# A change to a kernel

A Trainium2 kernel in raw Bass. Each change is traced through the code before it is run; then its result is given, and at the end why.

## The inputs

From the reference program:

~~~python
kernel_name = 'mk_conv_seq_d4_conv_nhwc384_r4_611aa4'
~~~

The reference program's inputs, by name, type and shape:

~~~text
x: float32 [4, 32, 32, 96]
L0_conv_sin: float32 [32, 32, 8]
L0_conv_cos: float32 [32, 32, 8]
L0_conv_mask: float32 [12, 1024, 1024]
L0_conv_pos_w: float32 [3, 3, 1, 96]
L0_conv_pos_b: float32 [96]
L0_conv_ln1_g: float32 [96]
L0_conv_ln1_b: float32 [96]
L0_conv_q_w: float32 [96, 96]
L0_conv_q_b: float32 [96]
L0_conv_k_w: float32 [96, 96]
L0_conv_k_b: float32 [96]
L0_conv_v_w: float32 [96, 96]
L0_conv_v_b: float32 [96]
L0_conv_lepe_w: float32 [5, 5, 1, 96]
L0_conv_lepe_b: float32 [96]
L0_conv_out_w: float32 [96, 96]
L0_conv_out_b: float32 [96]
L0_conv_ln2_g: float32 [96]
L0_conv_ln2_b: float32 [96]
L0_conv_fc1_w: float32 [96, 384]
L0_conv_fc1_b: float32 [384]
L0_conv_fc2_w: float32 [384, 96]
L0_conv_fc2_b: float32 [96]
L0_conv_dw_w: float32 [3, 3, 1, 384]
L0_conv_dw_b: float32 [384]
L1_conv_ln_g: float32 [96]
L1_conv_ln_b: float32 [96]
L1_conv_w_in: float32 [384, 96]
L1_conv_w_out: float32 [96, 192]
L1_conv_f_wih_fw: float32 [288, 192]
L1_conv_f_whh_fw: float32 [288, 96]
L1_conv_f_bih_fw: float32 [288]
L1_conv_f_bhh_fw: float32 [288]
L1_conv_f_wih_rv: float32 [288, 192]
L1_conv_f_whh_rv: float32 [288, 96]
L1_conv_f_bih_rv: float32 [288]
L1_conv_f_bhh_rv: float32 [288]
L1_conv_b_wih_fw: float32 [288, 192]
L1_conv_b_whh_fw: float32 [288, 96]
L1_conv_b_bih_fw: float32 [288]
L1_conv_b_bhh_fw: float32 [288]
L1_conv_b_wih_rv: float32 [288, 192]
L1_conv_b_whh_rv: float32 [288, 96]
L1_conv_b_bih_rv: float32 [288]
L1_conv_b_bhh_rv: float32 [288]
L2_conv_n1_g: float32 [96]
L2_conv_n1_b: float32 [96]
L2_conv_w_in: float32 [96, 192]
L2_conv_b_in: float32 [192]
L2_conv_k_conv: float32 [3, 3, 1, 192]
L2_conv_on_g: float32 [192]
L2_conv_on_b: float32 [192]
L2_conv_w_out: float32 [192, 96]
L2_conv_b_out: float32 [96]
L2_conv_n2_g: float32 [96]
L2_conv_n2_b: float32 [96]
L2_conv_w1: float32 [96, 384]
L2_conv_b1: float32 [384]
L2_conv_w2: float32 [384, 96]
L2_conv_b2: float32 [96]
L3_conv_n1_g: float32 [96]
L3_conv_n1_b: float32 [96]
L3_conv_w_in: float32 [96, 192]
L3_conv_b_in: float32 [192]
L3_conv_k_conv: float32 [3, 3, 1, 192]
L3_conv_on_g: float32 [192]
L3_conv_on_b: float32 [192]
L3_conv_w_out: float32 [192, 96]
L3_conv_b_out: float32 [96]
L3_conv_n2_g: float32 [96]
L3_conv_n2_b: float32 [96]
L3_conv_w1: float32 [96, 384]
L3_conv_b1: float32 [384]
L3_conv_w2: float32 [384, 96]
L3_conv_b2: float32 [96]
~~~

## The kernel

This version passes the check below. Parts that the changes do not touch are left out, as marked.

~~~python
import concourse.bass as bass
from concourse import mybir
from concourse.alu_op_type import AluOpType as ALU
from contextlib import ExitStack, contextmanager
F = mybir.dt.float32
BF = mybir.dt.bfloat16
H16 = mybir.dt.float16
ACT = mybir.ActivationFunctionType
AX = mybir.AxisListType
NB = 4
HH = 32
L = HH * HH
N = NB * L
C = 96
NH = 12
HD = C // NH
FFN = 4 * C
FT = FFN // 128
BANK = 512
def cols(b):
    return slice(b * L, (b + 1) * L)
RETIRED = []
@contextmanager
def semaphore(nc, name):
    handle = nc.alloc_semaphore(name=name)
    yield handle
    RETIRED.append(handle)
def recycle(nc):
    if RETIRED:
        nc.clear_and_free_semaphores(list(RETIRED))
        nc.all_engine_barrier()
        RETIRED.clear()
# ... lines 33 to 37 left out
        def _(sp):
            for dst, src in pairs[0::2]:
                sp.dma_start(dst, src).then_inc(sp_loaded, 16)
            sp.wait_ge(sp_loaded, 16 * len(pairs[0::2]))
        @block.scalar
        def _(act):
            for dst, src in pairs[1::2]:
                act.dma_start(dst, src).then_inc(act_loaded, 16)
            if pairs[1::2]:
                act.wait_ge(act_loaded, 16 * len(pairs[1::2]))
# ... lines 48 to 50 left out
        def _(po):
            for t in tensors[0::2]:
                po.memset(t, 0.0)
        @block.vector
        def _(ve):
            for t in tensors[1::2]:
                ve.memset(t, 0.0)
def border(padded, width):
    _, _, rows, columns = padded.shape
    inner = slice(width, rows - width)
    return [padded[:, :, 0:width, :], padded[:, :, rows - width:rows, :],
            padded[:, :, inner, 0:width], padded[:, :, inner, columns - width:columns]]
def layernorm(nc, tag, srcs, dsts, gains, biases, means, eps):
    n = len(srcs)
    average, collect, spread = means
    tiles = N // BANK
    with ExitStack() as ctx:
        sem = lambda name: ctx.enter_context(semaphore(nc, f"{tag}_{name}"))
        squares = [ctx.enter_context(nc.sbuf_tensor(f"{tag}_squares{h}", [C, 2, L], F)) for h in range(n)]
        deviation = ctx.enter_context(nc.sbuf_tensor(f"{tag}_deviation", [tiles, BANK], F))
        inverse = ctx.enter_context(nc.sbuf_tensor(f"{tag}_inverse", [C, BANK], F))
        mean = [ctx.enter_context(nc.psum_tensor(f"{tag}_mean{i}", [C, L], F)) for i in range(2)]
        var = ctx.enter_context(nc.psum_tensor(f"{tag}_var", [tiles, BANK], F))
        mean_ok, centered, squared, squares_used, dev_ok, inv_ok, spread_ok, scaled, done = map(
            sem, ("mean", "centered", "squared", "squares_used", "dev", "inv", "spread", "scaled", "done"))
        cleared = sem("cleared")
        block = ctx.enter_context(nc.Block())
        @block.gpsimd
        def _(po):
            po.memset(inverse[:, :], 0.0).then_inc(cleared, 1)
# ... lines 81 to 139 left out
    ring = 4
    with ExitStack() as ctx:
        product = [ctx.enter_context(nc.psum_tensor(f"{tag}_product{k}", [128, L], F)) for k in range(ring)]
        ready = ctx.enter_context(semaphore(nc, f"{tag}_ready"))
        taken = ctx.enter_context(semaphore(nc, f"{tag}_taken"))
        block = ctx.enter_context(nc.Block())
# ... lines 146 to 167 left out
    own, shared = work[:len(work) - on_tensor], work[len(work) - on_tensor:]
# ... lines 169 to 172 left out
        sem = lambda name: ctx.enter_context(semaphore(nc, f"{tag}_{name}"))
        tap_done, ident_ok, diag_ok, summed, taken = map(sem, ("tap_done", "ident", "diag", "summed", "taken"))
        ident = ctx.enter_context(nc.sbuf_tensor(f"{tag}_ident", [P, P], F))
        diag = {k: ctx.enter_context(nc.sbuf_tensor(f"{tag}_diag{k}", [P, T_, P], F)) for k in diag_jobs}
        out_ps = [ctx.enter_context(nc.psum_tensor(f"{tag}_sum{i}", [P, BANK], F)) for i in range(8)]
        block = ctx.enter_context(nc.Block())
        HALF = HH // 2
        part = lambda t, b, rows: t[:, cols(b)].rearrange("p (y x) -> p y x", y=HH)[:, 0:rows]
        @block.gpsimd
        def _(po):
            po.memset(ident[:, :], 0.0).then_inc(ident_ok, 1)
            po.wait_ge(ident_ok, 1)
            po.affine_select(out=ident[:, :], in_=ident[:, :], compare_op=ALU.not_equal, fill=1.0, base=0,
                             pattern=[[-1, P]], channel_multiplier=1).then_inc(ident_ok, 1)
# ... lines 187 to 258 left out
        block = ctx.enter_context(nc.Block())
# ... lines 260 to 279 left out
    def sb(n, s, d=F): return ctx.enter_context(nc.sbuf_tensor("g_" + n, s, d))
# ... lines 281 to 288 left out
        tmp = lambda n, s, d=F: c.enter_context(nc.sbuf_tensor("g_" + n, s, d))
        wih = [tmp(f"wih{k}", [K[k], ND * NG, C]) for k in range(2)]
        whh, rests = tmp("whh", [C + 1, ND * NG, C]), [tmp(f"rest{k}", [K[k], ND * NG, C]) for k in range(2)]
        ident, ones, row_max, largest = tmp("ident", [C + 1, C + 1]), tmp("ones", [1, C + 2]), \
            tmp("row_max", [C + 1, 1]), tmp("largest", [1, 1])
        power, scale = tmp("power", [C + 2, 1], I32), tmp("scale", [C + 2, 1], I32)
# ... lines 295 to 305 left out
            def _(po):
                po.memset(ones[:, :], 1.0).then_inc(ident_ok, 1)
                po.memset(ident[:, :], 0.0).then_inc(ident_ok, 1)
                po.wait_ge(ident_ok, 2)
                po.affine_select(out=ident[:, :], in_=ident[:, :], compare_op=ALU.not_equal, fill=1.0, base=0,
                                 pattern=[[-1, C + 1]], channel_multiplier=1).then_inc(ident_ok, 1)
            @block.scalar
            def _(act):
                act.activation(magnitude, whole, ACT.Abs).then_inc(absolute, 1)
                act.wait_ge(step, 8)
                act.activation(wp[:, 0, :, 0:C], whole, ACT.Copy).then_inc(high, 1)
            @block.tensor
            def _(pe):
                pe.wait_ge(step, 1)
                pe.wait_ge(ident_ok, 3)
                pe.matmul(in_row[:, :], row_max[:, :], ident[:, :], start=True, stop=True).then_inc(turned, 1)
                pe.wait_ge(step, 2)
                pe.matmul(everywhere[:, :], ones[:, :], largest[:, :], start=True, stop=True).then_inc(sent, 1)
# ... lines 324 to 358 left out
def gru_phase(nc, inner, Y, wi, wp, unscale):
    with ExitStack() as c:
        def sb(n, s, d=F): return c.enter_context(nc.sbuf_tensor("g_" + n, s, d))
        def sem(n): return c.enter_context(semaphore(nc, "g_" + n))
# ... lines 363 to 375 left out
        block = c.enter_context(nc.Block())
# ... lines 377 to 423 left out
        def _(ve):
# ... lines 425 to 437 left out
            def before_n(u, k, t, s):
                ve.wait_ge(zr_ok[u], s + 1)
                ve.wait_ge(n_mm[u], s + 1)
                ve.tensor_tensor_scan(flat(tn[u][:, :, :]), flat(gates[u][:, :, 0:6:2]),
                                      flat(n_terms[u, k][0:C, :, :, column(u, t)]),
                                      0.0, ALU.mult, ALU.add).then_inc(pre[u], 1)
            def z_times_h(u, t, s):
                ve.wait_ge(y_ok[u], s + 1)
                ve.scalar_tensor_tensor(e1[u][:, :, 1], gates[u][:, :, 3], -1.0, hs[u][:, 1 - t % 2, :, 1],
                                        ALU.add, ALU.mult).then_inc(zh[u], 1)
# ... lines 448 to 459 left out
            with ve.Fori(0, NC // UNROLL) as i:
                for kk in range(UNROLL):
                    k = kk % 2
                    for t in range(T):
                        s = (i * UNROLL + kk) * T + t
# ... lines 465 to 472 stand in the diff
        @block.scalar
        def _(act):
            to_gate, to_tanh = act.alloc_register("g_to_gate"), act.alloc_register("g_to_tanh")
            act.reg_load(to_gate, unscale[0:1, 0:1].bitcast(mybir.dt.int32))
            act.reg_load(to_tanh, unscale[0:1, 1:2].bitcast(mybir.dt.int32))
            act.preload_act_table(ACT.Sigmoid)
            with act.Fori(0, NC // UNROLL) as i:
                for kk in range(UNROLL):
                    k = kk % 2
                    for t in range(T):
                        s = (i * UNROLL + kk) * T + t
                        for u in range(2):
                            zr = zr_bank[u, k][0:C, :, :, :, column(u, t)].rearrange("p g d b -> p g (d b)")
                            act.wait_ge(zr_mm[u], s + 1)
                            act.activation(gates[u][:, :, 3:5].rearrange("p c g -> p g c"), zr, ACT.Sigmoid,
                                           scale=to_gate).then_inc(zr_ok[u], 1)
                            act.wait_ge(pre[u], s + 1)
                            act.activation(e1[u][:, :, 0], tn[u][:, :, 2], ACT.Tanh,
                                           scale=to_tanh).then_inc(n_ok[u], 1)
# ... lines 492 to 509 left out
CHUNKS_PER_HEAD = 4 * GROUPS_PER_HEAD
LAG = 2
def attention(nc, mask, q_rows, k_rows, v_tokens, o_parts):
    with ExitStack() as ctx:
        sb = lambda name, shape, dt=F: ctx.enter_context(nc.sbuf_tensor("a_" + name, shape, dt))
        sem = lambda name: ctx.enter_context(semaphore(nc, "a_" + name))
# ... lines 516 to 524 left out
        ident = sb("ident", [128, 128])
        scores = [ctx.enter_context(nc.psum_tensor(f"a_scores{i}", [128, L], F)) for i in range(2)]
        turned = [ctx.enter_context(nc.psum_tensor(f"a_turned{i}", [128, 4, 128], F)) for i in range(3)]
# ... lines 528 to 534 left out
        turned_ok = [sem(f"turned{i}") for i in range(2)]
# ... lines 536 to 538 left out
        block = ctx.enter_context(nc.Block())
# ... lines 540 to 712 left out
        def _(act):
# ... lines 714 to 718 left out
            def body(h, first, last):
                for m, gi, c in chunk_steps():
# ... lines 721 to 725 left out
                    act.activation(probs[m % 2][:, :], negated[m % 4][:, :], ACT.Exp, bias=negmax[m % 4][:, :],
                                   scale=-1.0).then_inc(expd, 1)
# ... lines 728 to 737 left out
def bass_program(nc, d):
# ... lines 739 to 742 left out
    with ExitStack() as ctx:
        x = ctx.enter_context(nc.sbuf_tensor("x", [C, N], F))
        eps5 = ctx.enter_context(nc.sbuf_tensor("eps5", [C, 1], F))
        eps6 = ctx.enter_context(nc.sbuf_tensor("eps6", [C, 1], F))
        average = {w: ctx.enter_context(nc.sbuf_tensor(f"average{w}", [C, C], F)) for w in (C, 2 * C)}
        collect = {w: ctx.enter_context(nc.sbuf_tensor(f"collect{w}", [C, 8, 8], F)) for w in (C, 2 * C)}
        spread = ctx.enter_context(nc.sbuf_tensor("spread", [C, 8, C], F))
        with semaphore(nc, "zeroed") as zeroed, nc.Block() as block:
            @block.gpsimd
            def _(po):
                po.memset(eps5[:, :], 1e-5)
                po.memset(eps6[:, :], 1e-6)
                for w in (C, 2 * C):
                    po.memset(average[w][:, :], 1.0 / w)
                    po.memset(collect[w][:, :, :], 0.0)
                po.memset(spread[:, :, :], 0.0).then_inc(zeroed, 1)
                po.wait_ge(zeroed, 1)
                for w in (C, 2 * C):
                    po.affine_select(out=collect[w][:, :, :], in_=collect[w][:, :, :], compare_op=ALU.not_equal,
                                     fill=1.0 / w, base=0, pattern=[[1, 8], [-1, 8]], channel_multiplier=0)
                po.affine_select(out=spread[:, :, :], in_=spread[:, :, :], compare_op=ALU.not_equal, fill=1.0,
                                 base=0, pattern=[[-1, 8], [0, C]], channel_multiplier=1)
        v, vector_pairs = packed_vectors(nc, ctx, d)
# ... lines 766 to 783 stand in the diff
CHANNEL_VECTORS += [(f"{layer}_{n}", 1 if n not in ("b_in", "on_g", "on_b") else 2) for layer in ("L2", "L3")
                    for n in ("n1_g", "n1_b", "b_in", "on_g", "on_b", "b_out", "n2_g", "n2_b", "b2")]
HIDDEN_VECTORS = [(n, FT) for n in ("L0_fc1_b", "L0_dw_b", "L2_b1", "L3_b1")]
def packed_vectors(nc, ctx, d):
    out, pairs = {}, []
    for table, names, rows in (("channel_vectors", CHANNEL_VECTORS, C), ("hidden_vectors", HIDDEN_VECTORS, 128)):
        t = ctx.enter_context(nc.sbuf_tensor(table, [rows, sum(tiles for _, tiles in names)], F))
        at = 0
        for name, tiles in names:
# ... lines 793 to 796 left out
def mlp_weights(nc, ctx, d, tag, v, w1, b1, w2, b2, conv=None):
    sb = lambda name, shape: ctx.enter_context(nc.sbuf_tensor(f"{tag}_{name}", shape, F))
    w = {"w1": sb("w1", [C, FFN]), "w2": sb("w2", [128, FT, C]), "b1": v[b1], "b2": v[b2]}
    pairs = [(w["w1"][:, :], d[w1]), (w["w2"][:, :, :], d[w2].rearrange("(f p) c -> p f c", p=128))]
    if conv:
        w["taps"], w["taps_b"] = sb("taps", [128, FT, 9]), v[conv[1]]
        pairs.append((w["taps"][:, :, :], d[conv[0]].rearrange("(f p) t -> p f t", p=128)))
    return w, pairs
def mlp(nc, tag, x, xn, w):
    recycle(nc)
    conv = "taps" in w
    with ExitStack() as ctx:
        sb = lambda name, shape, dt=F: ctx.enter_context(nc.sbuf_tensor(f"{tag}_{name}", shape, dt))
# ... lines 810 to 813 left out
        def gelu(act, f, b, psum):
            if conv:
                return act.activation(pad[f][:, b, 1:1 + HH, 1:1 + HH], psum.rearrange("p (y x) -> p y x", y=HH),
                                      ACT.Gelu, bias=w["b1"][:, f:f + 1])
            return act.activation(h[f][:, cols(b)], psum, ACT.Gelu, bias=w["b1"][:, f:f + 1])
        project(nc, tag + "_up", [xn[0:C, :]], lambda s, m: w["w1"][:, m * 128:(m + 1) * 128], FT, 128, gelu, "scalar")
        if conv:
            with semaphore(nc, f"{tag}_centre") as centre, nc.Block() as block:
                @block.vector
                def _(ve):
                    ve.tensor_scalar(w["taps"][:, :, 4], w["taps"][:, :, 4], 1.0, None, ALU.add).then_inc(centre, 1)
            depthwise(nc, tag + "_dw", [(pad[f], w["taps"][:, f, :], w["taps_b"][:, f:f + 1], None, h[f])
                                        for f in range(FT)], 3, 10)
        def add(ve, m, b, psum):
            return ve.scalar_tensor_tensor(x[:, cols(b)], psum, w["b2"][:, 0:1], x[:, cols(b)], ALU.add, ALU.add)
# ... lines 829 to 834 left out
        mlp_w, mlp_pairs = mlp_weights(nc, outer, d, "m0", v, "L0_fc1_w", "L0_fc1_b", "L0_fc2_w", "L0_fc2_b",
                                       ("L0_dw_w", "L0_dw_b"))
        with ExitStack() as ctx:
            sb = lambda name, shape, dt=F: ctx.enter_context(nc.sbuf_tensor("r_" + name, shape, dt))
            xn = sb("xn", [C + 1, N])
# ... lines 840 to 854 left out
                    def _(act):
                        for b in range(NB):
                            act.activation(xpad[:, b, 1:1 + HH, 1:1 + HH],
                                           x[:, cols(b)].rearrange("p (y x) -> p y x", y=HH), ACT.Copy)
# ... lines 859 to 923 left out
                def add_bias(act, m, b, psum):
                    return act.activation(vpad[:, b, 2:2 + HH, 2:2 + HH], psum.rearrange("p (y x) -> p y x", y=HH),
                                          ACT.Identity, bias=v["L0_v_b"][:, :])
# ... lines 927 to 943 left out
                    def _(act):
                        for i in range(N // BANK):
                            act.wait_ge(made, i + 1)
                            act.activation(vt[:, i // 2, (i % 2) * 4:(i % 2) * 4 + 4, :], tokens[i % 2][:, :, 0:C],
                                           ACT.Copy).then_inc(taken, 1)
# ... lines 949 to 951 left out
                def _(sp):
                    sp.wait_ge(sent, 16 * sends)
# ... lines 954 to 977 left out
            def _(act):
                for b in range(NB):
                    for half in range(2):
                        act.dma_start(norm[b * NH:(b + 1) * NH, :, half, :], o_parts[:, half, b, :, 8, :]
                                      ).then_inc(norm_in, 16)
# ... lines 983 to 1025 left out
            def add(ve, m, b, psum):
                return ve.scalar_tensor_tensor(x[:, cols(b)], psum, v["L0_out_b"][:, :], x[:, cols(b)], ALU.add,
                                               ALU.add)
# ... lines 1029 to 1032 left out
def gru_block(nc, d, x, v, mean96, eps5):
    with ExitStack() as outer:
        z = outer.enter_context(nc.sbuf_tensor("s_z", [C, 2, N], F))
        with ExitStack() as mid:
# ... lines 1037 to 1046 left out
                        def _(po):
                            po.memset(inner[0:C, :, :, :, 0:T], 0.0)
                            po.memset(inner[0:C, :, :, :, L + T:L + 2 * T], 0.0)
                            po.memset(inner[C:C + 2, 1, 0, :, :], 1.0)
                        @block.vector
                        def _(ve):
                            ve.memset(inner[C:C + 2, 1, 1:3, :, :], 0.0)
# ... lines 1054 to 1064 left out
            with ExitStack() as ctx:
                sem = lambda name: ctx.enter_context(semaphore(nc, "y_" + name))
                added, gated, multiplied = sem("added"), sem("gated"), sem("multiplied")
# ... lines 1068 to 1070 left out
                def _(ve):
                    for i in range(2 * NB):
                        a, b = pair[i // NB]
                        ve.tensor_tensor(y[:, a, cols(i % NB)], y[:, a, cols(i % NB)], y[:, b, cols(i % NB)],
                                         ALU.add).then_inc(added, 1)
# ... lines 1076 to 1080 left out
                def _(act):
                    for i in range(2 * NB):
                        a, b = pair[i // NB]
                        act.wait_ge(added, i + 1)
                        act.activation(y[:, b, cols(i % NB)], y[:, a, cols(i % NB)], ACT.Silu).then_inc(gated, 1)
        w_out = outer.enter_context(nc.sbuf_tensor("s_w_out", [C, 2, C], F))
        load(nc, "s_out", [(w_out[:, :, :], d["L1_w_out"].rearrange("(s p) c -> p s c", p=C))])
# ... lines 1088 to 1211 stand in the diff
    from concourse import mybir as _mybir
    from concourse.bass_utils import run_bass_kernel_spmd as _run
    a = {name: _np.asarray(value) for name, value in inputs.items()}
    pairs = _np.arange(C).reshape(-1, 2)[:, ::-1].reshape(-1)
    t = {"x": a["x"].reshape(N, C).T, "L0_mask": a["L0_conv_mask"]}
    for n in ("sin", "cos"):
        t["L0_" + n] = a["L0_conv_" + n].reshape(L, HD).T
# ... lines 1219 to 1228 left out
    for s, scan in enumerate(SCANS):
        ssm, way = scan.split("_")
# ... lines 1231 to 1237 left out
    for layer in ("L2", "L3"):
# ... lines 1239 to 1258 left out
~~~

## The check

Each version is built for the chip and then run in the instruction-level simulator with its race detector on. The run must end, and the outputs must be finite and agree with the reference within bounds. A version can fail by a data race, a semaphore race, a deadlock, NaN or inf, wrong values, a read of memory that it has not written, or a refusal by the build. The simulator fills memory that was never written with NaN and refuses most reads of bytes that still belong to an earlier tile.

## Change 1, to the kernel above

~~~diff
--- before.py
+++ after.py
@@ -465,8 +465,8 @@
                         before_n(0, k, t, s)
                         z_times_h(0, t, s)
                         new_h(0, t, s)
+                        before_n(1, k, t, s)
                         low_part(0, t, s)
-                        before_n(1, k, t, s)
                         z_times_h(1, t, s)
                         new_h(1, t, s)
                         low_part(1, t, s)
@@ -766,18 +766,14 @@
         mean96, mean192 = ((average[w][:, :], collect[w], spread) for w in (C, 2 * C))
         retention_block(nc, d, x, v, vector_pairs, mean96, eps6, q_rows, k_rows, o_parts)
         gru_block(nc, d, x, v, mean96, eps5)
-        ema, pairs = {}, []
+        ema, pairs = [], []
         for layer in ("L2", "L3"):
-            ema[layer], layer_pairs = ema_weights(nc, ctx, d, layer, v)
+            w, layer_pairs = ema_weights(nc, ctx, d, layer, v)
+            ema.append(w)
             pairs += layer_pairs
         load(nc, "ema", pairs)
-        for layer in ("L2", "L3"):
-            ema_block(nc, layer, ema[layer], x, mean96, mean192, eps5)
-        with semaphore(nc, "x_out") as x_out, nc.Block() as block:
-            @block.sync
-            def _(sp):
-                sp.dma_start(d["out"], x[:, :]).then_inc(x_out, 16)
-                sp.wait_ge(x_out, 16)
+        matrices = ema_prepare(nc, ctx, ema)
+        ema_layers(nc, ema, x, d["out"], matrices, collect[C], collect[2 * C], spread, eps5)
 CHANNEL_VECTORS = [("L0_" + n, 1) for n in ("pos_b", "ln1_g", "ln1_b", "q_b", "q_b_rot", "k_b", "k_b_rot", "v_b",
                                             "lepe_b", "out_b", "ln2_g", "ln2_b", "fc2_b")]
 CHANNEL_VECTORS += [("sign", 1), ("L1_ln_g", 1), ("L1_ln_b", 1)]
@@ -1088,124 +1084,426 @@
         def add(ve, m, b, psum):
             return ve.tensor_tensor(x[:, cols(b)], x[:, cols(b)], psum, ALU.add)
         project(nc, "s_out", [z[:, 0, :], z[:, 1, :]], lambda s, m: w_out[:, s, :], 1, C, add, "vector")
+ITEMS = 2 * NB
+TURNS = 8
+TAPS = 9
 def ema_weights(nc, ctx, d, layer, v):
     t_ = layer.lower()
     sb = lambda name, shape: ctx.enter_context(nc.sbuf_tensor(f"{t_}_{name}", shape, F))
-    w = {n: v[f"{layer}_{n}"] for n in ("n1_g", "n1_b", "b_in", "on_g", "on_b", "b_out", "n2_g", "n2_b")}
-    w.update(w_in=sb("w_in", [C, 2 * C]), w_out=sb("w_out", [C, 2, C]), taps=sb("taps", [C, 2, 9]))
-    w["mlp"], mlp_pairs = mlp_weights(nc, ctx, d, t_ + "_m", v, *(f"{layer}_{n}" for n in ("w1", "b1", "w2", "b2")))
-    return w, mlp_pairs + [
-        (w["w_in"][:, :], d[layer + "_w_in"]),
-        (w["w_out"][:, :, :], d[layer + "_w_out"].rearrange("(s p) c -> p s c", p=C)),
+    w = {n: v[f"{layer}_{n}"] for n in ("n1_g", "n1_b", "b_in", "on_g", "on_b", "b_out", "n2_g", "n2_b", "b2")}
+    w["b1"] = v[f"{layer}_b1"]
+    raw = dict(w_in=sb("w_in", [C, 2 * C]), w_out=sb("w_out", [C, 2, C]), w1=sb("w1", [C, FFN]))
+    w.update(raw=raw, w_in=sb("w_in_g", [C, 2 * C]), w_out=sb("w_out_g", [C, 2, C]), w1=sb("w1_g", [C, FFN]),
+             w2=sb("w2", [128, FT, C]), taps=sb("taps", [C, 2, TAPS]), in_bias=sb("in_bias", [C, 2]),
+             out_bias=sb("out_bias", [C, 1]), up_bias=sb("up_bias", [128, FT]), diag=sb("diag", [C, TAPS, C]))
+    return w, [
+        (raw["w_in"][:, :], d[layer + "_w_in"]),
+        (raw["w_out"][:, :, :], d[layer + "_w_out"].rearrange("(s p) c -> p s c", p=C)),
+        (raw["w1"][:, :], d[layer + "_w1"]),
+        (w["w2"][:, :, :], d[layer + "_w2"].rearrange("(f p) c -> p f c", p=128)),
         (w["taps"][:, :, :], d[layer + "_k_conv"].rearrange("(s p) t -> p s t", p=C))]
-def ema_block(nc, layer, v, x, mean96, mean192, eps5):
+def ema_prepare(nc, ctx, layers):
     recycle(nc)
-    t_ = layer.lower()
-    w_in, w_out, taps = v["w_in"], v["w_out"], v["taps"]
-    with ExitStack() as outer:
-        xn = outer.enter_context(nc.sbuf_tensor(f"{t_}_xn", [C, N], F))
-        layernorm(nc, t_ + "_n1", [x], [xn], [v["n1_g"][:, :]], [v["n1_b"][:, :]], mean96, eps5[:, :])
-        with ExitStack() as ctx:
-            sb = lambda name, shape: ctx.enter_context(nc.sbuf_tensor(f"{t_}_{name}", shape, F))
-            local = [sb(f"local{s}", [C, N]) for s in range(2)]
-            with ExitStack() as c2:
-                pad = [c2.enter_context(nc.sbuf_tensor(f"{t_}_pad{s}", [C, NB, HH + 2, HH + 2], F)) for s in range(2)]
-                clear(nc, t_, [strip for p in pad for strip in border(p, 1)])
-                def add_bias(act, m, b, psum):
-                    return act.activation(pad[m][:, b, 1:1 + HH, 1:1 + HH], psum.rearrange("p (y x) -> p y x", y=HH),
-                                          ACT.Identity, bias=v["b_in"][:, m:m + 1])
-                project(nc, t_ + "_in", [xn[:, :]], lambda s, m: w_in[:, m * C:(m + 1) * C], 2, C, add_bias, "scalar")
-                depthwise(nc, t_ + "_dw", [(pad[s], taps[:, s, :], None, None, local[s]) for s in range(2)], 3, 6)
-            mixed = [sb(f"mixed{s}", [C, N]) for s in range(2)]
-            ema_scans(nc, t_, local, mixed, xn)
-            layernorm(nc, t_ + "_on", mixed, local, [v["on_g"][:, s:s + 1] for s in range(2)],
-                      [v["on_b"][:, s:s + 1] for s in range(2)], mean192, eps5[:, :])
-            def add(ve, m, b, psum):
-                return ve.scalar_tensor_tensor(x[:, cols(b)], psum, v["b_out"][:, :], x[:, cols(b)], ALU.add, ALU.add)
-            project(nc, t_ + "_out", [t[:, :] for t in local], lambda s, m: w_out[:, s, :], 1, C, add, "vector")
-        layernorm(nc, t_ + "_n2", [x], [xn], [v["n2_g"][:, :]], [v["n2_b"][:, :]], mean96, eps5[:, :])
-        mlp(nc, t_ + "_m", x, xn, v["mlp"])
-def ema_scans(nc, tag, local, mixed, turned):
-    with ExitStack() as ctx:
-        sb = lambda name, shape: ctx.enter_context(nc.sbuf_tensor(f"{tag}_{name}", shape, F))
-        sem = lambda name: ctx.enter_context(semaphore(nc, f"{tag}_{name}"))
-        decay = [sb(f"decay{i}", [C, HH, HH]) for i in range(2)]
-        scan = [sb(f"scan{i}", [C, N]) for i in range(4)]
-        tenth = sb("e_tenth", [C, C])
-        total = [ctx.enter_context(nc.psum_tensor(f"{tag}_total{i}", [C, BANK], F)) for i in range(8)]
-        set_up, zeroed, turned_ok, scanned, paired, summed, taken = map(
-            sem, ("set_up", "zeroed", "turned_ok", "scanned", "paired", "summed", "taken"))
-        block = ctx.enter_context(nc.Block())
+    sb = lambda name, shape: ctx.enter_context(nc.sbuf_tensor("e_" + name, shape, F))
+    centre96, centre192 = sb("centre96", [C, C]), sb("centre192", [C, 2, 2 * C])
+    along_rows, along_columns = sb("along_rows", [128, 128]), sb("along_columns", [128, 128])
+    with ExitStack() as c:
+        tmp = lambda name, shape: c.enter_context(nc.sbuf_tensor("e_" + name, shape, F))
+        sem = lambda name: c.enter_context(semaphore(nc, "e_" + name))
+        ident, decay = tmp("ident", [128, 128]), tmp("decay", [128, HH])
+        forth, back = (tmp(n, [128, 2, 128]) for n in ("forth", "back"))
+        folded = c.enter_context(nc.psum_tensor("e_folded", [128, 2, 6], F))
+        filled, set_up, scanned, paired, bias_ok = map(sem, ("filled", "set_up", "scanned", "paired", "bias_ok"))
+        block = c.enter_context(nc.Block())
         @block.gpsimd
         def _(po):
-            for i in range(2):
-                po.memset(decay[i][:, :, :], 0.6).then_inc(set_up, 1)
-            po.memset(tenth[:, :], 0.0).then_inc(set_up, 1)
-            po.wait_ge(set_up, 3)
-            po.memset(decay[0][:, :, 0:1], 0.0).then_inc(zeroed, 1)
-            po.memset(decay[1][:, :, HH - 1:HH], 0.0).then_inc(zeroed, 1)
-            po.affine_select(out=tenth[:, :], in_=tenth[:, :], compare_op=ALU.not_equal, fill=0.1, base=0,
-                             pattern=[[-1, C]], channel_multiplier=1).then_inc(zeroed, 1)
-            for s in range(2):
-                for i in (0, 2):
-                    for b in range(NB):
-                        po.wait_ge(scanned, NB * (4 * s + i + 1) + b + 1)
-                        both = scan[i][:, cols(b)]
-                        po.tensor_tensor(both, both, scan[i + 1][:, cols(b)], ALU.add).then_inc(paired, 1)
+            po.memset(ident[:, :], 0.0).then_inc(filled, 1)
+            po.memset(decay[:, :], 0.6).then_inc(filled, 1)
+            po.memset(centre96[:, :], -1.0 / C).then_inc(filled, 1)
+            po.memset(centre192[:, :, :], -0.5 / C).then_inc(filled, 1)
+            po.wait_ge(filled, 4)
+            po.affine_select(out=ident[:, :], in_=ident[:, :], compare_op=ALU.not_equal, fill=1.0, base=0,
+                             pattern=[[-1, 128]], channel_multiplier=1).then_inc(set_up, 1)
+            po.affine_select(out=centre96[:, :], in_=centre96[:, :], compare_op=ALU.not_equal, fill=1.0 - 1.0 / C,
+                             base=0, pattern=[[-1, C]], channel_multiplier=1)
+            po.affine_select(out=centre192[:, :, :], in_=centre192[:, :, :], compare_op=ALU.not_equal,
+                             fill=1.0 - 0.5 / C, base=0, pattern=[[C, 2], [-1, 2 * C]], channel_multiplier=1)
         @block.scalar
         def _(act):
-            for s in range(2):
-                for b in range(NB):
-                    if s:
-                        act.wait_ge(scanned, 3 * NB + b + 1)
-                    act.activation(turned[:, cols(b)].rearrange("p (x y) -> p x y", x=HH),
-                                   local[s][:, cols(b)].rearrange("p (y x) -> p x y", x=HH),
-                                   ACT.Copy).then_inc(turned_ok, 1)
+            act.wait_ge(set_up, 1)
+            for w in layers:
+                for tap in range(TAPS):
+                    act.activation(w["diag"][:, tap, :], ident[0:C, 0:C], ACT.Identity, scale=w["taps"][:, 1, tap:tap + 1])
+        @block.tensor
+        def _(pe):
+            for i, w in enumerate(layers):
+                raw, to = w["raw"], folded[:, i, :]
+                for f in range(FT):
+                    pe.matmul(to[:, 3 + f:4 + f], raw["w1"][:, f * 128:(f + 1) * 128], w["n2_b"],
+                              start=(i == 0 and f == 0), stop=True, skip_group_check=True)
+                for m in range(2):
+                    pe.matmul(to[0:C, m:m + 1], raw["w_in"][:, m * C:(m + 1) * C], w["n1_b"], start=False, stop=True,
+                              skip_group_check=True)
+                for s in range(2):
+                    mm = pe.matmul(to[0:C, 2:3], raw["w_out"][:, s, :], w["on_b"][:, s:s + 1], start=False,
+                                   stop=(s == 1), skip_group_check=True)
+            mm.then_inc(bias_ok, 1)
         @block.vector
         def _(ve):
-            def add_local(s):
-                for j in range(N // BANK):
-                    bank = slice(j * BANK, (j + 1) * BANK)
-                    ve.wait_ge(summed, s * (N // BANK) + j + 1)
-                    ve.tensor_tensor(mixed[s][:, bank], local[s][:, bank], total[j][:, :], ALU.add).then_inc(taken, 1)
-            ve.wait_ge(zeroed, 3)
-            for s in range(2):
-                for i in range(4):
-                    dec = decay[i % 2][:, :, :].rearrange("p a b -> p (a b)")
-                    if i % 2:
-                        dec = dec[:, ::-1]
-                    for b in range(NB):
-                        if i == 2:
-                            ve.wait_ge(turned_ok, NB * s + b + 1)
-                        if s:
-                            ve.wait_ge(summed, 2 * b + 2)
-                        src, out = (local[s] if i < 2 else turned)[:, cols(b)], scan[i][:, cols(b)]
-                        if i % 2:
-                            src, out = src[:, ::-1], out[:, ::-1]
-                        ve.tensor_tensor_scan(out, dec, src, 0.0, ALU.mult, ALU.add).then_inc(scanned, 1)
-                    if s and i == 0:
-                        add_local(0)
-            add_local(1)
+            for w in layers:
+                raw = w["raw"]
+                ve.tensor_scalar(w["w_in"][:, :], raw["w_in"][:, :], w["n1_g"], None, ALU.mult)
+                ve.tensor_scalar(w["w1"][:, :], raw["w1"][:, :], w["n2_g"], None, ALU.mult)
+                for s in range(2):
+                    ve.tensor_scalar(w["w_out"][:, s, :], raw["w_out"][:, s, :], w["on_g"][:, s:s + 1], None, ALU.mult)
+            ve.wait_ge(filled, 2)
+            ve.wait_ge(set_up, 1)
+            for way, line in ((0, lambda t, n: t[:, n * HH:(n + 1) * HH]), (1, lambda t, n: t[:, n:128:4])):
+                for n in range(4):
+                    unit = line(ident, n)
+                    ve.tensor_tensor_scan(line(forth[:, way], n), decay[:, :], unit, 0.0, ALU.mult,
+                                          ALU.add).then_inc(scanned, 1)
+                    ve.tensor_tensor_scan(line(back[:, way], n)[:, ::-1], decay[:, :], unit[:, ::-1], 0.0, ALU.mult,
+                                          ALU.add).then_inc(scanned, 1)
+            ve.wait_ge(bias_ok, 1)
+            for i, w in enumerate(layers):
+                ve.tensor_tensor(w["in_bias"][:, :], folded[0:C, i, 0:2], w["b_in"], ALU.add)
+                ve.tensor_tensor(w["out_bias"][:, :], folded[0:C, i, 2:3], w["b_out"], ALU.add)
+                ve.tensor_tensor(w["up_bias"][:, :], folded[:, i, 3:6], w["b1"], ALU.add)
+            ve.wait_ge(scanned, 16)
+            ve.tensor_tensor(forth[:, :, :], forth[:, :, :], back[:, :, :], ALU.add).then_inc(paired, 1)
+            ve.wait_ge(paired, 1)
+            ve.scalar_tensor_tensor(along_rows[:, :], forth[:, 0], 0.1, ident[:, :], ALU.mult, ALU.add)
+            ve.tensor_scalar(along_columns[:, :], forth[:, 1], 0.1, None, ALU.mult)
+    return centre96, centre192, along_rows, along_columns
+def ema_layers(nc, layers, x, out, matrices, collect96, collect192, spread, eps5):
+    recycle(nc)
+    centre96, centre192, along_rows, along_columns = matrices
+    weights = lambda i: layers[i // NB]
+    own = lambda i: slice((i % NB) * L, (i % NB + 1) * L)
+    part = lambda i, h: slice((i % NB) * L + h * BANK, (i % NB) * L + (h + 1) * BANK)
+    bank = lambda h: slice(h * BANK, (h + 1) * BANK)
+    with ExitStack() as c:
+        sb = lambda name, shape: c.enter_context(nc.sbuf_tensor("e_" + name, shape, F))
+        sem = lambda name: c.enter_context(semaphore(nc, "e_" + name))
+        f_squares, m_squares, e_squares = sb("f_squares", [C, L]), sb("m_squares", [C, L]), sb("e_squares", [C, 2, L])
+        f_dev, m_dev, e_dev = (sb(n, [8, 128]) for n in ("f_dev", "m_dev", "e_dev"))
+        f_inv, m_inv, e_inv = (sb(n, [8, 128]) for n in ("f_inv", "m_inv", "e_inv"))
+        f_xn, m_xn, e_xn = sb("f_xn", [C, L]), sb("m_xn", [C, L]), sb("e_xn", [C, 2, L])
+        pad = [sb(f"pad{i}", [C, 2, HH + 2, HH + 2]) for i in range(2)]
+        local = [sb(f"local{i}", [C, 2, L]) for i in range(2)]
+        tokens = sb("tokens", [128, 2 * TURNS, 2 * C])
+        hidden = sb("hidden", [128, FT, L])
+        mix = [c.enter_context(nc.psum_tensor(f"e_mix{i}", [C, L], F)) for i in range(2)]
+        turn = [c.enter_context(nc.psum_tensor(f"e_turn{i}", [128, BANK], F)) for i in range(2)]
+        ring = [c.enter_context(nc.psum_tensor(f"e_ring{i}", [128, BANK], F)) for i in range(2)]
+        f_centred, f_var, f_spread, in_ready = map(sem, ("f_centred", "f_var", "f_spread", "in_ready"))
+        m_centred, m_var, m_spread, up_ready, down_ready = map(
+            sem, ("m_centred", "m_var", "m_spread", "up_ready", "down_ready"))
+        conv_ready, turned, mixed, e_var, e_spread, out_ready = map(
+            sem, ("conv_ready", "turned", "mixed", "e_var", "e_spread", "out_ready"))
+        f_squared, f_rooted, padded, conv_taken, turn_taken = map(
+            sem, ("f_squared", "f_rooted", "padded", "conv_taken", "turn_taken"))
+        e_squared, e_rooted, m_squared, m_rooted, gelu_ok = map(
+            sem, ("e_squared", "e_rooted", "m_squared", "m_rooted", "gelu_ok"))
+        f_inverted, f_normed, tapped, e_inverted, e_normed, e_added, m_inverted, m_normed, m_added = map(
+            sem, ("f_inverted", "f_normed", "tapped", "e_inverted", "e_normed", "e_added", "m_inverted", "m_normed",
+                  "m_added"))
+        f_copied, m_copied, e_copied = map(sem, ("f_copied", "m_copied", "e_copied"))
+        edges, stored = sem("edges"), sem("stored")
+        block = c.enter_context(nc.Block())
+        def stages(k):
+            return [i if 0 <= i < ITEMS else None for i in (k, k - 1, k - 2, k - 3)]
+        slots = range(ITEMS + 3)
+        @block.gpsimd
+        def _(po):
+            for p in pad:
+                for strip in border(p, 1):
+                    po.memset(strip, 0.0).then_inc(edges, 1)
+        @block.sync
+        def _(sp):
+            for i in range(NB, ITEMS):
+                sp.wait_ge(m_added, 2 * (i + 1))
+                sp.dma_start(out[:, own(i)], x[:, own(i)]).then_inc(stored, 16)
+            sp.wait_ge(stored, 16 * NB)
         @block.tensor
         def _(pe):
-            pe.wait_ge(zeroed, 3)
-            for s in range(2):
-                for i in (0, 2):
-                    for j in range(N // BANK):
-                        b, half = j // 2, j % 2
-                        y0 = half * HH // 2
-                        if half == 0:
-                            pe.wait_ge(paired, NB * (2 * s + i // 2) + b + 1)
-                        if i == 0:
-                            if s:
-                                pe.wait_ge(taken, j + 1)
-                            term = scan[0][:, j * BANK:(j + 1) * BANK]
+            def centre(to, i, done):
+                for h in range(2):
+                    pe.matmul(to[:, bank(h)], centre96[:, :], x[:, part(i, h)], start=True, stop=True).then_inc(done, 1)
+            def variance(to, collect, tiles, done):
+                for n, t in enumerate(tiles):
+                    for j in range(TURNS):
+                        mm = pe.matmul(to[0:8, 0:128], collect[:, j, :], t[:, j * 128:(j + 1) * 128],
+                                       start=(n == 0 and j == 0), stop=(n == len(tiles) - 1 and j == TURNS - 1))
+                mm.then_inc(done, 1)
+            def spread_half(to, h, inverse, done):
+                for j in range(4):
+                    mm = pe.matmul(to[0:C, j * 128:(j + 1) * 128], spread[0:8, 4 * h + j, :], inverse[:, :],
+                                   start=(j == 0), stop=True, skip_group_check=True)
+                mm.then_inc(done, 1)
+            def turn_pairs(e, pairs):
+                for p in pairs:
+                    pe.wait_ge(turn_taken, TURNS * e + p - 1) if p >= 2 else None
+                    for s in range(2):
+                        j = (2 * p + s) % TURNS
+                        for m in range(2):
+                            t = local[e % 2][:, m, :]
+                            block_of = t[:, j * 128:(j + 1) * 128] if p < TURNS // 2 else t[:, j:L:TURNS]
+                            mm = pe.matmul(turn[p % 2][:, s * 2 * C:(s + 1) * 2 * C], block_of, centre192[:, m, :],
+                                           start=(s == 0 and m == 0), stop=(m == 1), skip_group_check=True)
+                    mm.then_inc(turned, 1)
+            def mix_tile(m):
+                w = slice(m * C, (m + 1) * C)
+                for j in range(TURNS):
+                    pe.matmul(mix[m][:, j * 128:(j + 1) * 128], tokens[:, j, w], along_rows[:, :], start=(j % 4 == 0),
+                              stop=False, skip_group_check=True)
+                for j in range(TURNS):
+                    for h in range(2):
+                        mm = pe.matmul(mix[m][:, h * BANK + j:(h + 1) * BANK:TURNS], tokens[:, TURNS + j, w],
+                                       along_columns[:, h * 64:(h + 1) * 64], start=False, stop=(j == TURNS - 1),
+                                       skip_group_check=True)
+                mm.then_inc(mixed, 1)
+            def project_in(f, h):
+                pe.wait_ge(f_normed, 2 * f + h + 1)
+                for m in range(2):
+                    if h:
+                        pe.wait_ge(padded, 4 * f + m + 1)
+                    elif m:
+                        pe.wait_ge(f_normed, 2 * (f + 1))
+                    pe.matmul(ring[m][0:C, :], weights(f)["w_in"][:, m * C:(m + 1) * C], f_xn[:, bank(h)],
+                              start=True, stop=True).then_inc(in_ready, 1)
+            def project_up(m, units):
+                for u in units:
+                    h, f = u // FT, u % FT
+                    pe.wait_ge(m_normed, 2 * m + h + 1)
+                    if u >= 2:
+                        pe.wait_ge(gelu_ok, 2 * FT * m + u - 1)
+                    pe.matmul(ring[u % 2][:, :], weights(m)["w1"][:, f * 128:(f + 1) * 128], m_xn[:, bank(h)],
+                              start=True, stop=True).then_inc(up_ready, 1)
+            def convolve(v):
+                pe.wait_ge(padded, 4 * (v + 1))
+                for tap in range(TAPS):
+                    dy, dx = tap // 3, tap % 3
+                    mm = pe.matmul(turn[0][0:C, :], weights(v)["diag"][:, tap, :],
+                                   pad[v % 2][:, 1, 16 + dy:32 + dy, dx:dx + HH], start=(tap == 0),
+                                   stop=(tap == TAPS - 1))
+                mm.then_inc(conv_ready, 1)
+            for k in slots:
+                f, v, e, m = stages(k)
+                if k >= 3:
+                    pe.wait_ge(e_added, 2 * (k - 2))
+                if f is not None:
+                    if f >= NB:
+                        pe.wait_ge(m_added, 2 * (f - NB + 1))
+                    centre(mix[0], f, f_centred)
+                if m is not None:
+                    centre(mix[1], m, m_centred)
+                if e is not None:
+                    pe.wait_ge(tapped, 2 * TAPS * (e + 1))
+                    pe.wait_ge(conv_taken, e + 1)
+                    turn_pairs(e, range(0, 4))
+                if f is not None:
+                    pe.wait_ge(f_squared, f + 1)
+                    variance(ring[0], collect96, [f_squares], f_var)
+                if m is not None:
+                    pe.wait_ge(m_squared, m + 1)
+                    variance(ring[1], collect96, [m_squares], m_var)
+                if e is not None:
+                    turn_pairs(e, range(4, 8))
+                if f is not None:
+                    pe.wait_ge(f_inverted, f + 1)
+                    spread_half(ring[0], 0, f_inv, f_spread)
+                    if m is not None:
+                        pe.wait_ge(m_rooted, m + 1)
+                    spread_half(ring[1], 1, f_inv, f_spread)
+                if m is not None:
+                    pe.wait_ge(m_inverted, m + 1)
+                    for h in range(2):
+                        if f is not None:
+                            pe.wait_ge(f_normed, 2 * f + h + 1)
+                        spread_half(ring[h], h, m_inv, m_spread)
+                if m is not None:
+                    pe.wait_ge(m_normed, 2 * (m + 1))
+                if f is not None:
+                    project_in(f, 0)
+                if e is not None:
+                    if f is not None:
+                        pe.wait_ge(f_normed, 2 * (f + 1))
+                    pe.wait_ge(turn_taken, TURNS * (e + 1))
+                    mix_tile(0)
+                if f is not None:
+                    project_in(f, 1)
+                if m is not None:
+                    if f is not None:
+                        pe.wait_ge(padded, 4 * (f + 1))
+                    project_up(m, range(0, 2))
+                if e is not None:
+                    mix_tile(1)
+                if m is not None:
+                    project_up(m, range(2, 4))
+                if v is not None:
+                    convolve(v)
+                if m is not None:
+                    project_up(m, range(4, 6))
+                    for h in range(2):
+                        pe.wait_ge(gelu_ok, 2 * FT * m + FT * (h + 1) + (2 - h if h == 0 else 0))
+                        for t in range(FT):
+                            mm = pe.matmul(ring[h][0:C, :], weights(m)["w2"][:, t, :], hidden[:, t, bank(h)],
+                                           start=(t == 0), stop=(t == FT - 1))
+                        mm.then_inc(down_ready, 1)
+                if e is not None:
+                    pe.wait_ge(e_squared, 2 * (e + 1))
+                    if m is not None:
+                        pe.wait_ge(m_added, 2 * (m + 1))
+                    elif f is not None:
+                        pe.wait_ge(padded, 4 * (f + 1))
+                    variance(ring[0], collect192, [e_squares[:, 0, :], e_squares[:, 1, :]], e_var)
+                    pe.wait_ge(e_inverted, e + 1)
+                    spread_half(ring[1], 0, e_inv, e_spread)
+                    spread_half(ring[0], 1, e_inv, e_spread)
+                    for h in range(2):
+                        pe.wait_ge(e_normed, 4 * e + 2 * (h + 1))
+                        for s in range(2):
+                            mm = pe.matmul(ring[1 - h][0:C, :], weights(e)["w_out"][:, s, :], e_xn[:, s, bank(h)],
+                                           start=(s == 0), stop=(s == 1))
+                        mm.then_inc(out_ready, 1)
+        @block.scalar
+        def _(act):
+            def take_turns(e, pairs):
+                for p in pairs:
+                    act.wait_ge(turned, TURNS * e + p + 1)
+                    act.activation(tokens[:, 2 * p:2 * p + 2, :].rearrange("p a b -> p (a b)"), turn[p % 2][:, 0:4 * C],
+                                   ACT.Copy).then_inc(turn_taken, 1)
+            def root(out_, ring_, ready, count, done):
+                act.wait_ge(ready, count)
+                act.activation(out_[:, :], ring_[0:8, 0:128], ACT.Sqrt, bias=eps5[0:8]).then_inc(done, 1)
+            def take_in(f, h):
+                for m in range(2):
+                    act.wait_ge(in_ready, 4 * f + 2 * h + m + 1)
+                    act.activation(pad[f % 2][:, m, 1 + 16 * h:17 + 16 * h, 1:1 + HH],
+                                   ring[m][0:C, :].rearrange("p (y x) -> p y x", x=HH), ACT.Identity,
+                                   bias=weights(f)["in_bias"][:, m:m + 1]).then_inc(padded, 1)
+            def gelu(m, units):
+                for u in units:
+                    h, f = u // FT, u % FT
+                    act.wait_ge(up_ready, 2 * FT * m + u + 1)
+                    act.activation(hidden[:, f, bank(h)], ring[u % 2][:, :], ACT.Gelu,
+                                   bias=weights(m)["up_bias"][:, f:f + 1]).then_inc(gelu_ok, 1)
+            act.wait_ge(edges, 8)
+            for k in slots:
+                f, v, e, m = stages(k)
+                if f is not None:
+                    act.wait_ge(f_centred, 2 * (f + 1))
+                    act.activation(f_squares[:, :], mix[0][:, :], ACT.Square).then_inc(f_squared, 1)
+                    if f:
+                        act.wait_ge(in_ready, 4 * f)
+                    act.activation(f_xn[:, :], mix[0][:, :], ACT.Copy).then_inc(f_copied, 1)
+                if m is not None:
+                    act.wait_ge(m_centred, 2 * (m + 1))
+                    act.activation(m_squares[:, :], mix[1][:, :], ACT.Square).then_inc(m_squared, 1)
+                    if m:
+                        act.wait_ge(up_ready, 2 * FT * m)
+                    act.activation(m_xn[:, :], mix[1][:, :], ACT.Copy).then_inc(m_copied, 1)
+                if e is not None:
+                    take_turns(e, range(0, 4))
+                if f is not None:
+                    root(f_dev, ring[0], f_var, f + 1, f_rooted)
+                if m is not None:
+                    root(m_dev, ring[1], m_var, m + 1, m_rooted)
+                if e is not None:
+                    take_turns(e, range(4, 8))
+                if f is not None:
+                    if f >= 2:
+                        act.wait_ge(tapped, 2 * TAPS * (f - 1))
+                        act.wait_ge(conv_ready, f - 1)
+                    take_in(f, 0)
+                    take_in(f, 1)
+                if e is not None:
+                    act.wait_ge(mixed, 2 * e + 1)
+                    act.activation(e_squares[:, 0, :], mix[0][:, :], ACT.Square).then_inc(e_squared, 1)
+                    if e:
+                        act.wait_ge(out_ready, 2 * e)
+                    act.activation(e_xn[:, 0, :], mix[0][:, :], ACT.Copy).then_inc(e_copied, 1)
+                if m is not None:
+                    gelu(m, range(0, 2))
+                if e is not None:
+                    act.wait_ge(mixed, 2 * e + 2)
+                    act.activation(e_squares[:, 1, :], mix[1][:, :], ACT.Square).then_inc(e_squared, 1)
+                    act.activation(e_xn[:, 1, :], mix[1][:, :], ACT.Copy).then_inc(e_copied, 1)
+                if m is not None:
+                    gelu(m, range(2, 4))
+                if v is not None:
+                    act.wait_ge(conv_ready, v + 1)
+                    act.activation(local[v % 2][:, 1, bank(1)], turn[0][0:C, :], ACT.Copy).then_inc(conv_taken, 1)
+                if m is not None:
+                    gelu(m, range(4, 6))
+                if e is not None:
+                    root(e_dev, ring[0], e_var, e + 1, e_rooted)
+        @block.vector
+        def _(ve):
+            def taps(v, first, last):
+                rows = local[v % 2][:, 0, :].rearrange("p (y x) -> p y x", x=HH), \
+                    local[v % 2][:, 1, bank(0)].rearrange("p (y x) -> p y x", x=HH)
+                for tap in range(first, last):
+                    dy, dx = tap // 3, tap % 3
+                    for m, n in ((0, HH), (1, HH // 2)):
+                        window, by = pad[v % 2][:, m, dy:dy + n, dx:dx + HH], weights(v)["taps"][:, m, tap:tap + 1]
+                        if tap == 0:
+                            ve.tensor_scalar(rows[m], window, by, None, ALU.mult).then_inc(tapped, 1)
                         else:
-                            columns = scan[2][:, cols(b)].rearrange("p (x y) -> p y x", x=HH)
-                            term = columns[:, y0:y0 + HH // 2, :]
-                        mm = pe.matmul(total[j][:, :], tenth[:, :], term, start=(i == 0), stop=(i == 2))
-                        if i == 2:
-                            mm.then_inc(summed, 1)
+                            ve.wait_ge(tapped, 2 * TAPS * v + 2 * tap + m - 1)
+                            ve.scalar_tensor_tensor(rows[m], window, by, rows[m], ALU.mult, ALU.add).then_inc(tapped, 1)
+            def invert(to, dev, rooted, count, done):
+                ve.wait_ge(rooted, count)
+                ve.reciprocal(to[:, :], dev[:, :]).then_inc(done, 1)
+            for k in slots:
+                f, v, e, m = stages(k)
+                if v is not None:
+                    ve.wait_ge(padded, 4 * (v + 1))
+                    if v >= 2:
+                        ve.wait_ge(turned, TURNS * (v - 1))
+                    taps(v, 0, 3)
+                if f is not None:
+                    invert(f_inv, f_dev, f_rooted, f + 1, f_inverted)
+                if m is not None:
+                    invert(m_inv, m_dev, m_rooted, m + 1, m_inverted)
+                if v is not None:
+                    taps(v, 3, 4)
+                if f is not None:
+                    for h in range(2):
+                        ve.wait_ge(f_spread, 2 * f + h + 1)
+                        ve.wait_ge(f_copied, f + 1)
+                        ve.tensor_tensor(f_xn[:, bank(h)], f_xn[:, bank(h)], ring[h][0:C, :],
+                                         ALU.mult).then_inc(f_normed, 1)
+                if m is not None:
+                    for h in range(2):
+                        ve.wait_ge(m_spread, 2 * m + h + 1)
+                        ve.wait_ge(m_copied, m + 1)
+                        ve.tensor_tensor(m_xn[:, bank(h)], m_xn[:, bank(h)], ring[h][0:C, :],
+                                         ALU.mult).then_inc(m_normed, 1)
+                if v is not None:
+                    taps(v, 4, 8)
+                if m is not None:
+                    for h in range(2):
+                        ve.wait_ge(down_ready, 2 * m + h + 1)
+                        ve.scalar_tensor_tensor(x[:, part(m, h)], ring[h][0:C, :], weights(m)["b2"], x[:, part(m, h)],
+                                                ALU.add, ALU.add).then_inc(m_added, 1)
+                if e is not None:
+                    invert(e_inv, e_dev, e_rooted, e + 1, e_inverted)
+                if v is not None:
+                    taps(v, 8, 9)
+                if e is not None:
+                    for h in range(2):
+                        ve.wait_ge(e_spread, 2 * e + h + 1)
+                        ve.wait_ge(e_copied, 2 * (e + 1))
+                        for s in range(2):
+                            ve.tensor_tensor(e_xn[:, s, bank(h)], e_xn[:, s, bank(h)], ring[1 - h][0:C, :],
+                                             ALU.mult).then_inc(e_normed, 1)
+                    for h in range(2):
+                        ve.wait_ge(out_ready, 2 * e + h + 1)
+                        ve.scalar_tensor_tensor(x[:, part(e, h)], ring[1 - h][0:C, :], weights(e)["out_bias"][:, :],
+                                                x[:, part(e, h)], ALU.add, ALU.add).then_inc(e_added, 1)
 def kernel(**inputs):
     import numpy as _np
     import concourse.bacc as _bacc
~~~

### Trace

1. Hunks in order.
 - GRU DVE loop: `before_n(1, k, t, s)` moves ahead of `low_part(0, t, s)`; touches `zr_ok[1]`, `n_mm[1]`, `pre[1]`, `tn[1]`.
 - `bass_program`: `ema` becomes a list; `ema_block` and the final DMA give way to `ema_prepare` and `ema_layers`.
 - `ema_weights`: raw and gain-folded weights, folded biases, `diag`.
 - `ema_prepare`: centring and mixing matrices, bias folding in PSUM `e_folded`.
 - `ema_layers`: a pipeline of 8 items (2 layers x 4 batches) over 11 slots, PSUM `mix`, `turn`, `ring`, about 40 semaphores.

2. GRU move. Can `before_n(1)` wait on something that `low_part(0)` at the same s releases? It needs `zr_ok[1]` s+1. ACT gives that after tanh(0), which needs `pre[0]` s+1, already issued. `tn[1]` is free because `new_h(1)` of the previous step follows that tanh. The PE body and `low_part` are left out; ACT takes u=0 then u=1, and nothing printed closes a cycle.

3. Space. `mix` is [96,1024] fp32, 4 KiB, two banks each: 4 banks; `turn` 2; `ring` 2: 8 exactly, and `e_folded` is released first. SBUF in `ema_layers`: squares 16 KiB, xn 16, pads 18, local 16, tokens 12, hidden 12, small 3: about 93 KiB. With x at 16 and weights near 20 the total is far below 208 KiB.

4. `ema_prepare` matrices. `centre192` selects p + 96m - q = 0 and fills 1 - 1/192 over -1/192: correct centring. `ident` and `decay` are read by DVE after `filled` 2 and `set_up` 1; `set_up` itself follows `filled` 4. Scans: 2 ways x 4 lines x 2 = 16, matching `wait_ge(scanned, 16)`. Way 0 uses 32-token rows. Way 1 must match `t[:, j:L:TURNS]`: l = 8i + j gives x = 8(i%4)+j, y = i//4, so `t[:, n:128:4]` is one image column. The diagonal counts twice, as in the old forward plus backward scans, and `along_rows` adds the identity once. Equal to the old mixing.

5. Bias folding. Does `start=(i == 0 and f == 0)` leave garbage? That matmul writes 128 partitions, so it clears the bank's bits on all four quadrants. The Trainium skill's PSUM page says a matmul without the flag overwrites where the bit is clear. Column 2 is overwritten at s=0 and added at s=1. Raw weights times `n1_b`, `n2_b`, `on_b` are right because gains apply only to the folded copies. DVE waits `bias_ok` on the last matmul, and each add has only one PSUM input. Closed.

6. Front stage. Slot 0: `centre(mix[0],0)`, `f_centred`=2, ACT squares and copies, PE variance into `ring[0]` rows 0:8, ACT root, DVE reciprocal, then spreads. `collect[:, j, :]` puts 1/C in column j, giving row j; `spread[0:8, j, :]` returns row j. `f_normed` 1 and 2 gate `project_in`. In slot 1 does the variance overwrite `ring[0]` before `take_in` read it? It waits `f_squared` 2, which ACT, strict FIFO, issues after slot 0's `take_in`. Slot 2 is the same. From slot 3, `e_added` 2(k-2) covers both rings and both `mix`.

7. Conv. `project_in(f,1)` waits `padded` 4f+1 and 4f+2, the two half-0 reads. Pad reuse: f=2 waits `tapped` 18 and `conv_ready` 1, all item 0's taps. Tap chain: before tap 1, m=0, v=0 the wait is 0+2+0-1 = 1; for m=1 it is 2. Right. Tile 1 rows 16..31 come from PE with `pad[...,16+dy:32+dy,...]` and ACT writes `bank(1)`; DVE writes `bank(0)`. Borders: 2 pads x 4 strips = 8, ACT waits `edges` 8, and `padded` carries that to DVE and PE. The in-bias goes only to the interior, so padding stays zero.

8. Turning. Slot 2, e=0: `tapped` 18 and `conv_taken` 1 free `turn[0]` and complete `local[0]`. Pair 2 waits `turn_taken` 1. `convolve` rewrites `turn[0]` only after `turn_taken` 8(e+1). `tokens` for item e+1 is written only after `turned` 8(e+1)+1, behind `mix_tile` in PE order, which the TensorE page states for matmuls. `local[v%2]` reuse at v=2 waits `turned` 8, item 0's pairs. Closed.

9. Mixing. `start=(j % 4 == 0)` clears one bank at columns 0 and 512; other row blocks find clear bits. Every column has its bit set before the stride-8 column pass, which accumulates. That output holds 64 values, matching `along_columns[:, h*64:(h+1)*64]`. `mix[0]` is free by `f_normed`, `mix[1]` by `m_normed` (each follows its copy).

10. MLP rings, slot 5 (f=5, v=4, e=3, m=2). The m spread waits `f_normed` 11 and 12 before each ring; `project_up` 0 and 1 wait `padded` 24; u=2 waits `gelu_ok` 13, unit 0. Down half 0 waits 12+5 = 17, covering u=4, the last reader of `ring[0]`; half 1 waits 18, covering u=5. Then e waits `m_added` 6. `spread_half(ring[1],0)` and `ring[0]` follow `e_inverted`, hence the root; the outputs wait `e_normed` 14 and 16, two per half. Correct.

11. Deadlock? PE turn pair 6 waits `turn_taken` 8e+5, which ACT reaches after both roots; both variances are already issued. ACT `take_in(f,1)` needs `project_in(f,1)`, behind `mix_tile(0)`, which needs only earlier turns. ACT's first gelu waits for `mixed` 2e+1, issued earlier. DVE taps 8 come after `invert(e_inv...)`, whose variance waits `m_added`, issued before it. `convolve` itself waits only for `padded`. No cycle.

12. Ends. Slot 10 has m=7 alone: `e_added` 16 is exactly 8 items x 2. L3's f=4 waits `m_added` 2, made in slot 3. Output DMAs for items 4..7 wait `m_added` 10..16, and only the full 64 on `stored` is waited for. `e_xn` reuse waits `out_ready` 2e, `f_xn` `in_ready` 4f, `m_xn` `up_ready` 6m; each matches its increments.

13. Semaphores each have one incrementing engine, or DMA only for `stored`. Both new functions call `recycle` first. `eps5[0:8]` is an [8,1] bias starting at partition 0, legal for ACT.

14. Weighing: the riskiest new access is reuse of the two `ring` banks between DVE, ACT and PE; `e_added`, `f_normed`, `padded`, `gelu_ok` and `m_added` are among the waits that close the handovers. The remaining doubt is the unseen `low_part` and PE body in the GRU. The forecast is a pass.

Verdict before the run: it passes the check (chance of passing: 82 in 100).

### Result

The version passed the check. It also gave the right result on a Trainium2 chip.

## Why change 1 passed

A near version failed with a data race:

~~~text
PsumBankConflict: PSUM bank conflict (core 0): DVE READ(e_ring1) and the earlier PE WRITE(e_ring1) both use PSUM bank 7, partitions 0-31, and nothing orders them: the earlier instruction is PE instruction #47223 and engine DVE is only synchronized with PE instructions through #47221.
Prior Instruction I-13597 :  PE Matmult out=[dt.float32@e_ring1_set:[[512, 96], [1, 512]]] in=[dt.float32@e_f_xn_set:[[1024, 96], [1, 512]], dt.float32@l2_w_in_g_set+96:[[192, 96], [1, 96]]] start_tensor_calc=True stop_tensor_calc=True tile_size=(128, 128) tile_position=(0, 0)  update:S[e_in_ready]++1
[cut]
~~~

From that version to this one:

~~~diff
--- before.py
+++ after.py
@@ -1270,4 +1270,6 @@
                     if h:
                         pe.wait_ge(padded, 4 * f + m + 1)
+                    elif m:
+                        pe.wait_ge(f_normed, 2 * (f + 1))
                     pe.matmul(ring[m][0:C, :], weights(f)["w_in"][:, m * C:(m + 1) * C], f_xn[:, bank(h)],
                               start=True, stop=True).then_inc(in_ready, 1)
~~~

The tightest spot is `project_in(f, 0)`. For m=0 it overwrites `ring[0]`, and for m=1 it overwrites `ring[1]`. `spread_half` put the inverse deviations there, and DVE multiplies them into `f_xn`, raising `f_normed` to 2f+1 and then 2f+2.

The opening wait, `f_normed` 2f+1, proves only that the `ring[0]` read is done. The line `pe.wait_ge(f_normed, 2 * (f + 1))` under `elif m:` holds the m=1 matmul until `ring[1]` has been read.

The near version lacked that line. Its message names a PE matmul into `e_ring1` with `l2_w_in_g_set+96`, which is the m=1 half of the weights, against `DVE READ(e_ring1)` in bank 7. The DVE instruction is cut off; it is likely the h=1 multiply. The new line is needed in slots 0, 1 and 2. From slot 3 to slot 7, `pe.wait_ge(m_normed, 2 * (m + 1))` already comes first, and DVE raises it after `f_normed`.

The rule comes from the message and the Trainium skill's PSUM page: a TensorE write and a VectorE read of one bank and quadrant must be ordered. The page says such an overlap raises PSUM_COLLISION on the chip. The near version on a chip: not run.

The trace in hindsight. The forecast was right. Step 6 decided it with "`f_normed` 1 and 2 gate `project_in`", though it never quoted the `elif m:` line or asked what its absence would do; step 14 named the right buffers.

Step 11 is false where it says `mix_tile(0)` "needs only earlier turns": the code also waits `f_normed` 2(f+1) when f is present. That closes no cycle, since DVE reaches it through `f_rooted` and `f_spread`, issued earlier.

Step 2 rested on `new_h`, `low_part` and the PE body, all left out. The passing result settles that doubt for the GRU move.

To carry over. When one PSUM ring carries several roles in a pipeline, check each matmul against the last reader of its own bank, above all in the first slots, where a stage that would add a covering wait is absent.
